# A change to a kernel

A Trainium2 kernel in raw Bass. Each change is traced through the code before it is run; then its result is given, and at the end why.

## The inputs

From the reference program:

~~~python
kernel_name = 'mk_flamingo_gated_d1_seqx_r4_503bc7'
~~~

The reference program's inputs, by name, type and shape:

~~~text
x: float32 [16, 256, 256]
ctx_1024: float32 [16, 120, 256]
g_xattn: float32 [1]
g_ffn: float32 [1]
L0_xattn_fm_w: float32 [16, 16]
L0_xattn_fm_b: float32 [16]
L0_xattn_fc_w: float32 [256, 512]
L0_xattn_fc_b: float32 [256]
L0_ffn_gate_query: float32 [16, 256]
L0_ffn_log_temp: float32 []
L0_ffn_w1: float32 [16, 256, 1024]
L0_ffn_b1: float32 [16, 1024]
L0_ffn_w2: float32 [16, 1024, 256]
L0_ffn_b2: float32 [16, 256]
~~~

## The kernel

This version passes the check below. Parts that the changes do not touch are left out, as marked.

~~~python
from contextlib import ExitStack
import numpy as np
import concourse.bass as bass
from concourse import mybir
F32 = mybir.dt.float32
F32R = mybir.dt.float32r
I32 = mybir.dt.int32
U32 = mybir.dt.uint32
ALU = mybir.AluOpType
ACT = mybir.ActivationFunctionType
AX = mybir.AxisListType.X
P = 128
B, N, D = 16, 256, 256
KC = 120
HEADS, HD = 16, 16
EXP = 2 * HD
HG = P // EXP
G = HEADS // HG
T = N // P
KD = D // P
UNITS = T * G
E, FF = 16, 1024
M = FF // P
CAP = int(512 * 2.0 / E)
HB = 8
SINKHORN = 6
EPS = 1e-5
SCALE = 1.0 / 16.0
class Arena:
    def __init__(self, nc, start, end):
        self.nc, self.at, self.end = nc, start, end
    def take(self, name, shape, dt=F32):
        size = 4 * int(np.prod(shape[1:]))
        size += -size % 32
        assert self.at + size <= self.end, (name, self.at + size, self.end)
# ... lines 36 to 67 stand in the diff
    with eng.Fori(2, B - 2, 2) as i:
        body(i, 0)
        body(i + 1, 1)
    body(B - 2, 0)
    body(B - 1, 1)
def attention(nc, dram, keep, arena):
    with ExitStack() as ctx:
        sb = arena.take
        def ps(name):
            return ctx.enter_context(nc.psum_tensor(name, [P, 512], F32))
        def sem(name):
            return ctx.enter_context(nc.semaphore(name))
        ident, x2_all, logits = keep["ident"], keep["x2_all"], keep["logits"]
        block_w = sb("block_w", [P, 2, P])
        sign = sb("sign", [P, 1])
        sign_bits = sb("sign_bits", [P, 1], I32)
        bias_b = sb("bias_b", [P, 1])
        sign_bias = sb("sign_bias", [P, 1])
        head_mask = sb("head_mask", [P, HG])
        fc_w = sb("fc_w", [P, G, D])
        fc_bias = sb("fc_bias", [P, D])
        gate_in = sb("gate_in", [P, 2])
        tanh_x = sb("tanh_x", [P, 1])
        log_temp = sb("log_temp", [P, 1])
        inv_temp = sb("inv_temp", [P, 1])
        router_w = sb("router_w", [P, KD, E])
        neg_half = sb("neg_half", [P, T])
        eps = sb("eps", [P, T])
        x_in = [sb(f"x_in{p}", [P, T, D]) for p in range(2)]
        ctx_in = [sb(f"ctx_in{p}", [KC, D]) for p in range(2)]
        x_bias = [sb(f"x_bias{p}", [P, T, D]) for p in range(2)]
        feat = [sb(f"feat{p}", [P, G, N + KC]) for p in range(2)]
        k_block = [sb(f"k_block{p}", [P, G, HG * KC]) for p in range(2)]
        v_one = [sb(f"v_one{p}", [KC, HEADS, EXP + 1]) for p in range(2)]
        x1_out = [sb(f"x1_out{p}", [P, T, D]) for p in range(2)]
        stat1 = sb("stat1", [P, T, 6])
        mean_var1 = sb("mean_var1", [P, T, 2])
        var_eps1 = sb("var_eps1", [P, T])
        rstd1 = sb("rstd1", [P, T])
        xn = sb("xn", [P, T, D])
        xnT = sb("xnT", [P, KD, N])
        cT = sb("cT", [P, KD, KC])
        row_max = [sb(f"row_max{i}", [P, HG]) for i in range(2)]
        prob = [sb(f"prob{i}", [P, HG * KC]) for i in range(4)]
        probT = [sb(f"probT{i}", [KC, HG * P]) for i in range(2)]
        recip = [sb(f"recip{i}", [P, HG]) for i in range(2)]
        attn = [sb(f"attn{t}", [P, G * P]) for t in range(T)]
        attnT = sb("attnT", [P, G * P])
        stat2 = sb("stat2", [P, 6])
        mean_var2 = [sb(f"mean_var2{t}", [P, 2]) for t in range(T)]
        var_eps2 = sb("var_eps2", [P, 1])
        rstd2 = [sb(f"rstd2{t}", [P, 1]) for t in range(T)]
        x2 = [sb(f"x2{t}", [P, D]) for t in range(T)]
        x2T = sb("x2T", [P, KD * P])
        score_ps = [ps(f"score_ps{i}") for i in range(2)]
        probT_ps = [ps(f"probT_ps{i}") for i in range(2)]
        value_ps = [ps(f"value_ps{i}") for i in range(2)]
        bank_a = ps("bank_a")
        bank_b = ps("bank_b")
        weights_in = sem("weights_in")
        zeroed = sem("zeroed")
        blocks_in = sem("blocks_in")
        made = sem("made")
        masks_made = sem("masks_made")
        dve_const = sem("dve_const")
        act_const = sem("act_const")
        x_loaded = [sem(f"x_loaded{p}") for p in range(2)]
        x1_stored = [sem(f"x1_stored{p}") for p in range(2)]
        stats1_raw, stats1_done = sem("stats1_raw"), sem("stats1_done")
        var1_done, rstd1_done, xn_done = sem("var1_done"), sem("rstd1_done"), sem("xn_done")
        x_bias_done = sem("x_bias_done")
        k_block_done = sem("k_block_done")
        a_filled, a_emptied = sem("a_filled"), sem("a_emptied")
        b_filled, b_emptied = sem("b_filled"), sem("b_emptied")
        scored, max_done, shifted, exp_done = sem("scored"), sem("max_done"), sem("shifted"), sem("exp_done")
        turned, turned_out = sem("turned"), sem("turned_out")
        valued, recip_done, normed = sem("valued"), sem("recip_done"), sem("normed")
        x1_done, stats2_raw, stats2_done = sem("x1_done"), sem("stats2_raw"), sem("stats2_done")
        var2_done, rstd2_done, x2_done, x2_kept = sem("var2_done"), sem("rstd2_done"), sem("x2_done"), sem("x2_kept")
        block = ctx.enter_context(nc.Block())
        @block.sync
        def _(sp):
            def load(b, p):
# ... lines 151 to 158 stand in the diff
            def store(b, p):
                sp.wait_ge(x1_done, T * b + T)
                sp.dma_start(dram["x1"][bass.ds(b * P, P), :], x1_out[p][:, :, :].rearrange("p t d -> p (t d)")
                             ).then_inc(x1_stored[p], 16)
            load(0, 0)
            sp.wait_ge(zeroed, 1)
            for j in range(2 * HG):
                sp.dma_start(block_w[HD * j:HD * j + HD, j // HG, EXP * (j % HG):EXP * (j % HG) + EXP]
                             .rearrange("d (s e) -> d s e", s=2),
                             dram["fm_wT"].rearrange("d (s e) -> d s e", s=1).to_broadcast([HD, 2, HD])
                             ).then_inc(blocks_in, 16)
                sp.dma_start(bias_b[HD * j:HD * j + HD, :], dram["fm_b"]).then_inc(blocks_in, 16)
            load(1, 1)
            sp.dma_start(gate_in[:, 0:1], dram["g_xattn"].partition_broadcast(P)).then_inc(weights_in, 16)
            sp.dma_start(gate_in[:, 1:2], dram["g_ffn"].partition_broadcast(P)).then_inc(weights_in, 16)
            sp.dma_start(log_temp[:, :], dram["log_temp"].partition_broadcast(P)).then_inc(weights_in, 16)
            sp.dma_start(fc_bias[:, :], dram["fc_b"].partition_broadcast(P)).then_inc(weights_in, 16)
            sp.dma_start(fc_w[:, :, :], dram["fc_wT"].rearrange("(g p) d -> p g d", p=P)).then_inc(weights_in, 16)
            sp.dma_start(router_w[:, :, :], dram["gate_queryT"].rearrange("(k p) e -> p k e", p=P)
                         ).then_inc(weights_in, 16)
            load(2, 0)
            load(3, 1)
            store(0, 0)
            with sp.Fori(2, B - 3, 2) as i:
                load(i + 2, 0)
                store(i - 1, 1)
                load(i + 3, 1)
                store(i, 0)
            for b in range(B - 3, B):
                store(b, b % 2)
            for p in range(2):
                sp.wait_ge(x1_stored[p], 16 * B // 2)
        @block.gpsimd
        def _(pool):
            pool.memset(block_w[:, :, :], 0.0).then_inc(zeroed, 1)
            pool.memset(ident[:, :], 0.0).then_inc(zeroed, 1)
            pool.wait_ge(zeroed, 2)
            pool.affine_select(out=ident[:, :], in_=ident[:, :], compare_op=ALU.not_equal, fill=1.0, base=0,
                               pattern=[[-1, P]], channel_multiplier=1).then_inc(made, 1)
            pool.iota(sign_bits[:, :], [[0, 1]], base=0, channel_multiplier=1).then_inc(made, 1)
            pool.memset(eps[:, :], EPS).then_inc(zeroed, 1)
            pool.memset(neg_half[:, :], -0.5).then_inc(made, 1)
            pool.wait_ge(made, 3)
            pool.wait_ge(zeroed, 3)
            def inv_std1(b):
                pool.wait_ge(stats1_done, b + 1)
                pool.tensor_tensor(var_eps1[:, :], mean_var1[:, :, 1], eps[:, 0:T], ALU.add).then_inc(var1_done, 1)
                pool.wait_ge(var1_done, b + 1)
                pool.tensor_tensor(rstd1[:, :], var_eps1[:, :], neg_half[:, 0:T], ALU.pow).then_inc(rstd1_done, 1)
            def inv_std2(b, t):
                n = T * b + t + 1
                pool.wait_ge(stats2_done, n)
                pool.tensor_tensor(var_eps2[:, :], mean_var2[t][:, 1:2], eps[:, 0:1], ALU.add).then_inc(var2_done, 1)
                pool.wait_ge(var2_done, n)
                pool.tensor_tensor(rstd2[t][:, :], var_eps2[:, :], neg_half[:, 0:1], ALU.pow).then_inc(rstd2_done, 1)
            def add_bias(b, p):
                pool.wait_ge(x_loaded[p], 16 * b + 32 - 16 * p)
                if not (isinstance(b, int) and b < 2):
                    pool.wait_ge(x1_done, T * (b - 1))
# ... lines 218 to 226 stand in the diff
                    k_block[p][:, g, :].rearrange("p (h k) -> p h k", h=HG),
                    feat[p][:, g, N:].rearrange("p (h k) -> p h k", h=1).to_broadcast([P, HG, KC]),
                    head_mask[:, :].rearrange("p (h k) -> p h k", k=1).to_broadcast([P, HG, KC]),
                    ALU.mult).then_inc(k_block_done, 1)
            def keep_x2(b, t):
                pool.wait_ge(x2_done, T * b + t + 1)
                pool.tensor_copy(x2_all[:, bass.ds(T * b + t, 1), :], x2[t][:, :].rearrange("p (a d) -> p a d", a=1)
                                 ).then_inc(x2_kept, 1)
            inv_std1(0)
# ... lines 236 to 264 stand in the diff
            act.activation(tanh_x[:, :], gate_in[:, 0:1], ACT.Tanh).then_inc(act_const, 1)
            act.activation(keep["tanh_f"][:, :], gate_in[:, 1:2], ACT.Tanh)
            act.preload_act_table_set("natural_log_exp_and_others")
            act.activation(inv_temp[:, :], log_temp[:, :], ACT.Exp, scale=-1.0).then_inc(act_const, 1)
            act.wait_ge(dve_const, 2)
            def exponent(s, b):
                u = UNITS * b + s
                act.wait_ge(shifted, u + 1)
                act.activation(prob[s % 4][:, :], prob[s % 4][:, :], ACT.Exp, scale=SCALE).then_inc(exp_done, 1)
            def copy_turned(s, b):
                u = UNITS * b + s
                act.wait_ge(turned, u + 1)
# ... lines 277 to 284 stand in the diff
                    ins = act.activation(xnT[:, :, :].rearrange("p k c -> p (k c)"), bank_a[:, :], ACT.Copy)
                elif step == "z":
                    ins = act.activation(feat[q][:, part, :], bank_a[:, 0:N + KC], ACT.Exp,
                                         bias=sign_bias[:, :], scale=sign[:, :])
                elif step == "oT":
                    ins = act.activation(attnT[:, :], bank_a[:, :], ACT.Copy)
# ... lines 291 to 315 stand in the diff
                u, g, t = UNITS * b + s, s % G, s // G
                if not (isinstance(b, int) and u < 2):
                    pe.wait_ge(shifted, u - 1)
                if t == 0:
                    pe.wait_ge(k_block_done, G * b + g + 1)
                pe.matmul(score_ps[s % 2][:, 0:HG * KC], feat[p][:, g, t * P:t * P + P], k_block[p][:, g, :],
                          start=True, stop=True).then_inc(scored, 1)
            def turn(s, b):
                u = UNITS * b + s
                pe.wait_ge(exp_done, u + 1)
                if not (isinstance(b, int) and u < 2):
                    pe.wait_ge(turned_out, u - 1)
                for h in range(HG):
                    ins = pe.transpose(probT_ps[s % 2][0:KC, h * P:h * P + P],
                                       prob[s % 4][:, h * KC:h * KC + KC], ident[:, :])
                ins.then_inc(turned, 1)
            def values(s, b, p):
                u, g = UNITS * b + s, s % G
                pe.wait_ge(turned_out, u + 1)
# ... lines 335 to 350 stand in the diff
                    pe.wait_ge(x_loaded[q], 16 * b + 32 - 16 * q)
                    for k in range(KD):
                        ins = pe.transpose(bank_a[:, k * KC:k * KC + KC], ctx_in[q][:, k * P:k * P + P],
                                           ident[0:KC, 0:KC])
                elif step == "xnT":
                    pe.wait_ge(xn_done, b + 1)
                    for k in range(KD):
                        for t in range(T):
                            ins = pe.transpose(bank_a[:, k * N + t * P:k * N + t * P + P],
                                               xn[:, t, k * P:k * P + P], ident[:, :])
                elif step == "z":
                    k, w = part // 2, part % 2
                    pe.matmul(bank_a[:, 0:N], block_w[:, w, :], xnT[:, k, :], start=True, stop=True)
                    ins = pe.matmul(bank_a[:, N:N + KC], block_w[:, w, :], cT[:, k, :], start=True, stop=True)
                elif step == "oT":
                    pe.wait_ge(normed, UNITS * b + G * (part + 1))
                    for g in range(G):
                        ins = pe.transpose(bank_a[:, g * P:g * P + P], attn[part][:, g * P:g * P + P], ident[:, :])
                else:
                    pe.wait_ge(x2_done, T * b + part + 1)
# ... lines 371 to 392 stand in the diff
                ins.then_inc(b_filled, 1)
            pe.wait_ge(made, 3)
# ... lines 395 to 403 stand in the diff
                first, last = isinstance(b, int) and b == 0, isinstance(b, int) and b == B - 1
                for s in range(UNITS):
                    if s < UNITS - 2:
# ... lines 407 to 432 stand in the diff
            dve.wait_ge(masks_made, 1)
            for h in range(HG):
                dve.memset(head_mask[EXP * h:EXP * h + EXP, h:h + 1], 1.0).then_inc(masks_made, 1)
            for p in range(2):
                dve.memset(v_one[p][:, :, EXP:EXP + 1], 1.0).then_inc(masks_made, 1)
            dve.wait_ge(made, 3)
            dve.tensor_scalar(sign_bits[:, :], sign_bits[:, :], 4, 1, ALU.logical_shift_right, ALU.bitwise_and
                              ).then_inc(stats1_raw, 1)
            dve.wait_ge(stats1_raw, 1)
            dve.tensor_scalar(sign[:, :], sign_bits[:, :], -2.0, 1.0, ALU.mult, ALU.add).then_inc(dve_const, 1)
            dve.wait_ge(dve_const, 1)
            dve.wait_ge(blocks_in, 2 * HG * 2 * 16)
            dve.tensor_tensor(sign_bias[:, :], bias_b[:, :], sign[:, :], ALU.mult).then_inc(dve_const, 1)
            dve.wait_ge(act_const, 2)
            dve.wait_ge(weights_in, 6 * 16)
            dve.tensor_scalar(fc_bias[:, :], fc_bias[:, :], tanh_x[:, 0:1], None, ALU.mult).then_inc(dve_const, 1)
            def stats(b, p):
                dve.wait_ge(x_loaded[p], 16 * b + 32 - 16 * p)
                for t in range(T):
                    dve.bn_stats(stat1[:, t, :], x_in[p][:, t, :]).then_inc(stats1_raw, 1)
                dve.wait_ge(stats1_raw, 1 + T * b + T)
                dve.memset(keep["spare_dve"][:, :], 0.0)
                for t in range(T):
                    ins = dve.bn_aggr(mean_var1[:, t, :], stat1[:, t, :])
                ins.then_inc(stats1_done, 1)
            def norm_x(b, p):
                dve.wait_ge(rstd1_done, b + 1)
                for t in range(T):
                    ins = dve.tensor_scalar(xn[:, t, :], x_in[p][:, t, :], mean_var1[:, t, 0:1], rstd1[:, t:t + 1],
                                            ALU.subtract, ALU.mult)
                ins.then_inc(xn_done, 1)
            def shift(s, b):
                u = UNITS * b + s
                tile = score_ps[s % 2][:, 0:HG * KC].rearrange("p (h k) -> p h k", h=HG)
                dve.wait_ge(scored, u + 1)
                dve.tensor_reduce(row_max[s % 2][:, :], tile, AX, ALU.max).then_inc(max_done, 1)
                dve.wait_ge(max_done, u + 1)
                if not (isinstance(b, int) and u < 4):
                    dve.wait_ge(turned, u - 3)
                dve.tensor_tensor(prob[s % 4][:, :].rearrange("p (h k) -> p h k", h=HG), tile,
                                  row_max[s % 2][:, :].rearrange("p (h k) -> p h k", k=1).to_broadcast([P, HG, KC]),
                                  ALU.subtract).then_inc(shifted, 1)
            def normalise(s, b):
                u, g, t = UNITS * b + s, s % G, s // G
                tile = value_ps[s % 2][:, 0:HG * (EXP + 1)].rearrange("p (h e) -> p h e", h=HG)
                dve.wait_ge(valued, u + 1)
                dve.reciprocal(recip[s % 2][:, :].rearrange("p (h k) -> p h k", k=1), tile[:, :, EXP:EXP + 1]
                               ).then_inc(recip_done, 1)
                dve.wait_ge(recip_done, u + 1)
# ... lines 482 to 490 stand in the diff
                elif step == "logits":
                    dve.tensor_scalar(logits[:, part, bass.ds(b, 1), :],
                                      bank_b[:, 0:E].rearrange("p (a e) -> p a e", a=1), inv_temp[:, 0:1], None,
                                      ALU.mult).then_inc(b_emptied, 1)
                else:
                    n = T * b + part + 1
                    dve.wait_ge(x_bias_done, b + 1)
                    if part == 0 and not (isinstance(b, int) and b < 2):
# ... lines 499 to 505 stand in the diff
                    dve.bn_aggr(mean_var2[part][:, :], stat2[:, :]).then_inc(stats2_done, 1)
            def norm_x2(b, t, q):
                n = T * b + t + 1
# ... lines 509 to 520 stand in the diff
                for s in range(UNITS):
                    if s < UNITS - 1:
# ... lines 523 to 550 stand in the diff
            return [arena.take(f"{name}{h}", shape, dt) for h in range(2)]
        def sem(name):
            return ctx.enter_context(nc.semaphore(name))
        ident, logits = keep["ident"], keep["logits"]
        slot_index, slot_gate = keep["slot_index"], keep["slot_gate"]
        Q = T * HB
        over_e = sb2("over_e", [P, Q, E])
        over_e_max = sb2("over_e_max", [P, Q])
        over_e_exp = sb2("over_e_exp", [P, Q, E])
        over_e_sum = sb2("over_e_sum", [P, Q])
        over_e_log = sb2("over_e_log", [P, Q])
        over_e_out = sb2("over_e_out", [P, Q, E])
        neg_max = sb2("neg_max", [P, 1])
        over_n_exp = sb2("over_n_exp", [P, N])
        over_n_sum = sb2("over_n_sum", [P, 1])
        over_n_log = sb2("over_n_log", [P, 1])
        over_n = sb2("over_n", [P, N])
        affinity = sb2("affinity", [P, N])
        top = sb2("top", [P, CAP])
        top_at = sb2("top_at", [P, CAP], U32)
        top_twice = sb2("top_twice", [P, 2, CAP])
        at_twice = sb2("at_twice", [P, 2, CAP])
        to_n_ps = [ctx.enter_context(nc.psum_tensor(f"to_n_ps{h}", [P, 512], F32)) for h in range(2)]
        to_e_ps = [ctx.enter_context(nc.psum_tensor(f"to_e_ps{h}", [P, 512], F32)) for h in range(2)]
        slot_ps = [ctx.enter_context(nc.psum_tensor(f"slot_ps{h}", [P, 512], F32)) for h in range(2)]
        e_max, e_shift, e_exp, e_sum, e_log, e_done = (sem("e_" + n) for n in ("max", "shift", "exp", "sum", "log", "done"))
        in_n, n_max, n_exp, n_log, n_done, in_e = (sem(n) for n in ("in_n", "n_max", "n_exp", "n_log", "n_done", "in_e"))
        gates_done, topped, listed, slots_turned, slots_kept, index_out = (
            sem(n) for n in ("gates_done", "topped", "listed", "slots_turned", "slots_kept", "index_out"))
        block = ctx.enter_context(nc.Block())
        def groups(tile):
            return tile.rearrange("p (q e) -> p q e", e=E)
        def wide(small):
            return small.rearrange("p (q e) -> p q e", e=1).to_broadcast([P, Q, E])
        def over_rounds(eng, body):
            body(0)
            with eng.Fori(1, SINKHORN, 1) as i:
                body(i)
        @block.vector
        def _(dve):
            def body(i):
                for h in range(2):
                    n = 2 * i + h + 1
                    if isinstance(i, int):
                        for t in range(T):
                            ins = dve.tensor_reduce(over_e_max[h][:, HB * t:HB * t + HB],
                                                    logits[:, t, HB * h:HB * h + HB, :], AX, ALU.max)
                        ins.then_inc(e_max, 1)
                        dve.wait_ge(e_max, n)
                        for t in range(T):
                            ins = dve.tensor_tensor(
                                over_e[h][:, HB * t:HB * t + HB, :], logits[:, t, HB * h:HB * h + HB, :],
                                wide(over_e_max[h][:, :])[:, HB * t:HB * t + HB, :], ALU.subtract)
                        ins.then_inc(e_shift, 1)
# ... lines 605 to 631 left out
            steps = 0
            dve.wait_ge(gates_done, 2)
            for r in range(CAP // 8):
                eight = slice(8 * r, 8 * r + 8)
                for h in range(2):
                    if r > 0:
                        dve.wait_ge(topped, steps - 1)
                    dve.max(top[h][:, eight], affinity[h][:, :]).then_inc(topped, 1)
                    steps += 1
                for h in range(2):
                    dve.wait_ge(topped, steps - 1 + h)
# ... lines 643 to 645 left out
                steps += 2
            dve.wait_ge(topped, steps)
# ... lines 648 to 652 left out
            for h in range(2):
                dve.wait_ge(slots_turned, h + 1)
                for k, table in enumerate((slot_index, slot_gate)):
# ... lines 656 to 662 left out
        def _(act):
# ... lines 664 to 682 left out
        def _(pe):
# ... lines 684 to 696 left out
            for h in range(2):
                pe.wait_ge(listed, 2 * h + 2)
                for k, twice in enumerate((at_twice, top_twice)):
# ... lines 700 to 703 left out
        def _(sp):
# ... lines 705 to 709 left out
def gather(nc, dram, keep, arena):
    with ExitStack() as ctx:
# ... lines 712 to 727 left out
        def early(b):
            return isinstance(b, int) and b < 2
# ... lines 730 to 736 left out
        def _(pool):
# ... lines 738 to 740 left out
        def _(sp):
# ... lines 742 to 748 left out
        def _(act):
            def body(b, p):
# ... lines 751 to 753 left out
                if not (isinstance(b, int) and b == 0):
# ... lines 755 to 764 left out
        def _(dve):
            dve.wait_ge(numbered, 1)
            def body(b, p):
# ... lines 768 to 777 left out
                if not (isinstance(b, int) and b == 0):
# ... lines 779 to 788 left out
        def _(pe):
            def body(b, p):
                pe.wait_ge(picked, b + 1)
                pe.wait_ge(lo_done, b + 1)
                for k in range(KD):
                    for c, out in enumerate((out_act, out_dve)):
                        if not early(b):
                            pe.wait_ge(out, KD * (b - 2) + k + 1)
                        for n, (t, part) in enumerate((t, part) for t in range(T) for part in (x_hi, x_lo)):
# ... lines 798 to 801 left out
def experts(nc, dram, keep, arena):
    with ExitStack() as ctx:
# ... lines 804 to 840 left out
        def is0(e):
            return isinstance(e, int) and e == 0
        @block.sync
        def _(sp):
# ... lines 845 to 856 left out
        def _(pool):
# ... lines 858 to 864 left out
        def _(act):
# ... lines 866 to 872 left out
            def body(e):
                for k in range(STEPS):
                    if k < 3 and not is0(e):
                        split_w_hi(e, M - 3 + k)
                    if k >= M + 3 and not (isinstance(e, int) and e == E - 1):
# ... lines 878 to 892 left out
        def _(dve):
# ... lines 894 to 936 left out
            def body(e):
                for k in range(STEPS):
# ... lines 939 to 951 left out
                    if not (isinstance(e, int) and e == E - 1):
# ... lines 953 to 962 left out
        def _(pe):
            def hidden_step(e, k):
# ... lines 965 to 971 left out
                for n, (d, w, x) in enumerate((d, w, x) for d in range(KD)
# ... lines 973 to 976 left out
            def out_step(e, k):
# ... lines 978 to 981 left out
                for t in range(TS):
                    for n, (x, w) in enumerate(((h_hi, w_hi), (h_hi, w_lo), (h_lo, w_hi))):
# ... lines 984 to 998 left out
def scatter(nc, dram, keep, arena):
    with ExitStack() as ctx:
# ... lines 1001 to 1024 left out
        def is0(j):
            return isinstance(j, int) and j == 0
# ... lines 1027 to 1029 left out
        def _(pool):
# ... lines 1031 to 1041 left out
        def _(sp):
# ... lines 1043 to 1064 left out
        def _(act):
# ... lines 1066 to 1072 left out
        def _(dve):
# ... lines 1074 to 1099 left out
        def _(pe):
            def body(j, p):
                for v in range(2):
                    pe.wait_ge(placed, 2 * j + v + 1)
                    pe.wait_ge(split_done, 2 * j + v + 1)
                    if v == 0 and not (isinstance(j, int) and j < 2):
                        pe.wait_ge(out_ready, j - 1)
                    for e in range(EH):
                        for n, part in enumerate((out_hi, out_lo)):
# ... lines 1109 to 1114 left out
def flamingo_layer(nc, dram):
# ... lines 1116 to 1130 left out
    keep["logits"] = phase3.take("logits", [P, T, B, E])
# ... lines 1132 to 1167 left out
~~~

## The check

Each version is built for the chip and then run in the instruction-level simulator with its race detector on. The run must end, and the outputs must be finite and agree with the reference within bounds. A version can fail by a data race, a semaphore race, a deadlock, NaN or inf, wrong values, a read of memory that it has not written, or a refusal by the build. The simulator fills memory that was never written with NaN and refuses most reads of bytes that still belong to an earlier tile.

## Change 1, to the kernel above

~~~diff
--- before.py
+++ after.py
@@ -36,32 +36,32 @@
         tensor = self.nc.alloc_sbuf_tensor_at(name, shape, dt, offset=self.at)
         self.at += size
         return tensor
-A_STEPS = [(0, "x2T", 0, -1), (1, "cT", 0, 1), (1, "oT", 1, -1), (2, "xnT", 0, 1), (3, "z", 0, 1), (4, "z", 1, 1),
-           (5, "z", 2, 1), (5, "oT", 0, 0), (6, "z", 3, 1), (6, "x2T", 1, -1)]
-B_STEPS = [(1, "logits", 0, -1), (3, "fc", 1, -1), (6, "fc", 0, 0), (7, "logits", 1, -1), (7, "v", 0, 1)]
-def kept(steps, b):
-    if not isinstance(b, int):
+A_STEPS = [(0, "cT", 0, 1), (2, "oT", 1, -1), (2, "xnT", 0, 1), (3, "z", 0, 1), (3, "x2T", 0, -1), (4, "z", 1, 1),
+           (5, "z", 2, 1), (6, "x2T", 1, -1), (6, "z", 3, 1), (7, "oT", 0, 0)]
+B_STEPS = [(0, "fc", 0, -1), (3, "fc", 1, -1), (4, "logits", 0, -1), (6, "logits", 1, -1), (7, "v", 0, 1)]
+A_PROLOGUE = [("cT", 0), ("xnT", 0), ("z", 0), ("z", 1), ("z", 2), ("z", 3)]
+B_PROLOGUE = [("v", 0)]
+def kept(steps, home):
+    if not isinstance(home, int):
         return steps
-    return [s for s in steps if 0 <= b + s[3] < B and (b < B or s[3] < 0)]
-def order_in(steps, prologue, b, step, part, offset):
-    names = [s[1:] for s in kept(steps, b)]
-    if isinstance(b, int) and b == 0:
-        before = prologue
+    return [s for s in steps if 0 <= home + s[3] < B and (home < B or s[3] < 0)]
+def in_slot(steps, home, slot):
+    return [s[1:] for s in kept(steps, home) if s[0] == slot]
+def uses_before(steps, prologue, step, part, b):
+    offset = next(s[3] for s in steps if s[1:3] == (step, part))
+    home = b - offset
+    if isinstance(home, int) and home < 0:
+        return prologue.index((step, part))
+    before = len(prologue)
+    if isinstance(home, int):
+        before += sum(len(kept(steps, h)) for h in range(home))
     else:
-        before = prologue + len(kept(steps, 0)) + len(steps) * (b - 1)
-        if isinstance(b, int) and b == B:
-            before = prologue + len(kept(steps, 0)) + len(steps) * (B - 2) + len(kept(steps, B - 1))
-    return before + names.index((step, part, offset))
-A_PROLOGUE = ["cT", "xnT", "z0", "z1", "z2", "z3"]
-B_PROLOGUE = ["v"]
-def use_a(b, step, part, offset):
-    if b is None:
-        return A_PROLOGUE.index(step if step != "z" else f"z{part}")
-    return order_in(A_STEPS, len(A_PROLOGUE), b, step, part, offset)
-def use_b(b, step, part, offset):
-    if b is None:
-        return 0
-    return order_in(B_STEPS, len(B_PROLOGUE), b, step, part, offset)
+        before += len(kept(steps, 0)) + len(steps) * (home - 1)
+    return before + [s[1:3] for s in kept(steps, home)].index((step, part))
+def use_a(step, part, b):
+    return uses_before(A_STEPS, A_PROLOGUE, step, part, b)
+def use_b(step, part, b):
+    return uses_before(B_STEPS, B_PROLOGUE, step, part, b)
 def over_batches(eng, body):
     body(0, 0)
     body(1, 1)
@@ -151,8 +151,7 @@
                 if not (isinstance(b, int) and b < 2):
                     sp.wait_ge(xn_done, b - 1)
                     sp.wait_ge(x_bias_done, b - 1)
-                    home, first = (None, 0) if isinstance(b, int) and b == 2 else (b - 3, 1)
-                    sp.wait_ge(a_filled, use_a(home, "cT", 0, first) + 1)
+                    sp.wait_ge(a_filled, use_a("cT", 0, b - 2) + 1)
                 sp.dma_start(x_in[p][:, :, :], dram["x"][bass.ds(b * N, N), :].rearrange("(t p) d -> p t d", p=P)
                              ).then_inc(x_loaded[p], 16)
                 sp.dma_start(ctx_in[p][:, :], dram["ctx"][bass.ds(b * KC, KC), :]).then_inc(x_loaded[p], 16)
@@ -218,9 +217,8 @@
                 for t in range(T):
                     ins = pool.tensor_tensor(x_bias[p][:, t, :], x_in[p][:, t, :], fc_bias[:, :], ALU.add)
                 ins.then_inc(x_bias_done, 1)
-            def block_keys(b, p, g, home):
-                n = use_a(home, "z", g, 1)
-                pool.wait_ge(a_emptied, n + 1)
+            def block_keys(b, p, g):
+                pool.wait_ge(a_emptied, use_a("z", g, b) + 1)
                 if not (isinstance(b, int) and b < 2):
                     pool.wait_ge(scored, UNITS * (b - 1))
                 pool.tensor_tensor(
@@ -236,29 +234,30 @@
             pool.wait_ge(dve_const, 3)
             add_bias(0, 0)
             for g in range(G):
-                block_keys(0, 0, g, None)
+                block_keys(0, 0, g)
             def batch(b, p):
                 first, last = isinstance(b, int) and b == 0, isinstance(b, int) and b == B - 1
+                if not last:
+                    inv_std1(b + 1)
                 if not first:
+                    inv_std2(b - 1, 0)
                     keep_x2(b - 1, 0)
                 if not last:
-                    inv_std1(b + 1)
-                if not last:
-                    block_keys(b + 1, 1 - p, 0, b)
+                    for g in range(2):
+                        block_keys(b + 1, 1 - p, g)
                 if not first:
                     inv_std2(b - 1, 1)
                 if not last:
-                    for g in range(1, G):
-                        block_keys(b + 1, 1 - p, g, b)
+                    block_keys(b + 1, 1 - p, 2)
                 if not first:
                     keep_x2(b - 1, 1)
-                inv_std2(b, 0)
                 if not last:
+                    block_keys(b + 1, 1 - p, 3)
                     add_bias(b + 1, 1 - p)
             over_batches(pool, batch)
-            keep_x2(B - 1, 0)
-            inv_std2(B - 1, 1)
-            keep_x2(B - 1, 1)
+            for t in range(T):
+                inv_std2(B - 1, t)
+                keep_x2(B - 1, t)
         @block.scalar
         def _(act):
             act.wait_ge(weights_in, 6 * 16)
@@ -277,8 +276,8 @@
                 if not (isinstance(b, int) and u < 2):
                     act.wait_ge(valued, u - 1)
                 act.activation(probT[s % 2][:, :], probT_ps[s % 2][0:KC, :], ACT.Copy).then_inc(turned_out, 1)
-            def empty_a(home, q, step, part, offset):
-                act.wait_ge(a_filled, use_a(home, step, part, offset) + 1)
+            def empty_a(step, part, b, q):
+                act.wait_ge(a_filled, use_a(step, part, b) + 1)
                 if step == "cT":
                     ins = act.activation(cT[:, :, :].rearrange("p k c -> p (k c)"), bank_a[:, 0:KD * KC], ACT.Copy)
                 elif step == "xnT":
@@ -291,25 +290,24 @@
                 else:
                     ins = act.activation(x2T[:, :], bank_a[:, 0:KD * P], ACT.Copy)
                 ins.then_inc(a_emptied, 1)
-            for step, part in (("cT", 0), ("xnT", 0), ("z", 0), ("z", 1), ("z", 2), ("z", 3)):
-                empty_a(None, 0, step, part, 1)
+            for step, part in A_PROLOGUE:
+                empty_a(step, part, 0, 0)
             exponent(0, 0)
             def batch(b, p):
                 for s in range(UNITS):
+                    steps = in_slot(A_STEPS, b, s)
+                    for step, part, offset in steps[:1]:
+                        empty_a(step, part, b + offset, (p + offset) % 2)
                     if s < UNITS - 1:
                         exponent(s + 1, b)
                     elif not (isinstance(b, int) and b == B - 1):
                         exponent(0, b + 1)
-                    steps = [x for x in kept(A_STEPS, b) if x[0] == s]
-                    for n, (_, step, part, offset) in enumerate(steps):
-                        if n == 1:
-                            copy_turned(s, b)
-                        empty_a(b, (p + offset) % 2, step, part, offset)
-                    if len(steps) < 2:
-                        copy_turned(s, b)
+                    copy_turned(s, b)
+                    for step, part, offset in steps[1:]:
+                        empty_a(step, part, b + offset, (p + offset) % 2)
             over_batches(act, batch)
-            for _, step, part, offset in kept(A_STEPS, B):
-                empty_a(B, 1, step, part, offset)
+            for _, step, part, _ in kept(A_STEPS, B):
+                empty_a(step, part, B - 1, 1)
         @block.tensor
         def _(pe):
             def scores(s, b, p):
@@ -335,16 +333,14 @@
                 if not (isinstance(b, int) and u < 2):
                     pe.wait_ge(normed, u - 1)
                 if s == 0:
-                    home = None if isinstance(b, int) and b == 0 else b - 1
-                    pe.wait_ge(b_emptied, use_b(home, "v", 0, 1) + 1)
+                    pe.wait_ge(b_emptied, use_b("v", 0, b) + 1)
                 for h in range(HG):
                     ins = pe.matmul(value_ps[s % 2][:, h * (EXP + 1):(h + 1) * (EXP + 1)],
                                     probT[s % 2][:, h * P:h * P + P], v_one[p][:, HG * g + h, :],
                                     start=True, stop=True)
                 ins.then_inc(valued, 1)
-            def fill_a(home, step, part, b, q):
-                offset = 1 if home is None else {"x2T": -1, "cT": 1, "xnT": 1, "z": 1, "oT": -part}[step]
-                n = use_a(home, step, part, offset)
+            def fill_a(step, part, b, q):
+                n = use_a(step, part, b)
                 if not (isinstance(n, int) and n == 0):
                     pe.wait_ge(a_emptied, n)
                 if step == "cT":
@@ -371,22 +367,21 @@
                     for k in range(KD):
                         ins = pe.transpose(bank_a[:, k * P:k * P + P], x2[part][:, k * P:k * P + P], ident[:, :])
                 ins.then_inc(a_filled, 1)
-            def fill_b(home, step, part, b, q, a_home):
-                offset = 1 if home is None else {"v": 1, "logits": -1, "fc": -part}[step]
-                n = use_b(home, step, part, offset)
+            def fill_b(step, part, b, q):
+                n = use_b(step, part, b)
                 if not (isinstance(n, int) and n == 0):
                     pe.wait_ge(b_emptied, n)
                 if step == "v":
-                    pe.wait_ge(a_emptied, use_a(a_home, "z", G - 1, 1) + 1)
+                    pe.wait_ge(a_emptied, use_a("z", G - 1, b) + 1)
                     for g in range(G):
                         ins = pe.transpose(bank_b[0:KC, g * P:g * P + P], feat[q][:, g, N:], ident[:, :])
                 elif step == "fc":
-                    pe.wait_ge(a_emptied, use_a(a_home, "oT", part, -part) + 1)
+                    pe.wait_ge(a_emptied, use_a("oT", part, b) + 1)
                     for g in range(G):
                         ins = pe.matmul(bank_b[:, 0:D], attnT[:, g * P:g * P + P], fc_w[:, g, :],
                                         start=(g == 0), stop=(g == G - 1))
                 else:
-                    pe.wait_ge(a_emptied, use_a(a_home, "x2T", part, -1) + 1)
+                    pe.wait_ge(a_emptied, use_a("x2T", part, b) + 1)
                     for k in range(KD):
                         ins = pe.matmul(bank_b[:, 0:E], x2T[:, k * P:k * P + P], router_w[:, k, :],
                                         start=(k == 0), stop=(k == KD - 1))
@@ -395,9 +390,9 @@
             pe.wait_ge(masks_made, 1 + HG + 2)
             pe.wait_ge(blocks_in, 2 * HG * 2 * 16)
             pe.wait_ge(weights_in, 6 * 16)
-            for step, part in (("cT", 0), ("xnT", 0), ("z", 0), ("z", 1), ("z", 2), ("z", 3)):
-                fill_a(None, step, part, 0, 0)
-            fill_b(None, "v", 0, 0, 0, None)
+            for step, part in A_PROLOGUE:
+                fill_a(step, part, 0, 0)
+            fill_b("v", 0, 0, 0)
             scores(0, 0, 0)
             scores(1, 0, 0)
             def batch(b, p):
@@ -407,26 +402,25 @@
                         scores(s + 2, b, p)
                     elif not last:
                         scores(s + 2 - UNITS, b + 1, 1 - p)
-                    steps = [x for x in kept(A_STEPS, b) if x[0] == s]
-                    for n, (_, step, part, offset) in enumerate(steps[:1]):
-                        fill_a(b, step, part, b + offset, (p + offset) % 2)
+                    steps = in_slot(A_STEPS, b, s)
+                    for step, part, offset in steps[:1]:
+                        fill_a(step, part, b + offset, (p + offset) % 2)
                     turn(s, b)
                     if s > 0:
                         values(s - 1, b, p)
                     elif not first:
                         values(UNITS - 1, b - 1, 1 - p)
-                    for _, step, part, offset in [x for x in kept(B_STEPS, b) if x[0] == s]:
-                        fill_b(b, step, part, b + offset, (p + offset) % 2, b)
-                    for _, step, part, offset in steps[1:]:
-                        fill_a(b, step, part, b + offset, (p + offset) % 2)
+                    for step, part, offset in in_slot(B_STEPS, b, s):
+                        fill_b(step, part, b + offset, (p + offset) % 2)
+                    for step, part, offset in steps[1:]:
+                        fill_a(step, part, b + offset, (p + offset) % 2)
             over_batches(pe, batch)
             values(UNITS - 1, B - 1, 1)
-            for _, step, part, offset in kept(A_STEPS, B):
-                fill_a(B, step, part, B - 1, 1)
-                if step == "x2T":
-                    fill_b(B, "logits", part, B - 1, 1, B)
-                else:
-                    fill_b(B, "fc", part, B - 1, 1, B)
+            for s in range(UNITS):
+                for step, part, _ in in_slot(A_STEPS, B, s):
+                    fill_a(step, part, B - 1, 1)
+                for step, part, _ in in_slot(B_STEPS, B, s):
+                    fill_b(step, part, B - 1, 1)
         @block.vector
         def _(dve):
             dve.memset(head_mask[:, :], 0.0).then_inc(masks_made, 1)
@@ -482,9 +476,8 @@
                 dve.tensor_tensor(attn[t][:, g * P:g * P + P].rearrange("p (h e) -> p h e", h=HG), tile[:, :, 0:EXP],
                                   recip[s % 2][:, :].rearrange("p (h k) -> p h k", k=1).to_broadcast([P, HG, EXP]),
                                   ALU.mult).then_inc(normed, 1)
-            def empty_b(home, step, part, b, q):
-                offset = 1 if home is None else {"v": 1, "logits": -1, "fc": -part}[step]
-                dve.wait_ge(b_filled, use_b(home, step, part, offset) + 1)
+            def empty_b(step, part, b, q):
+                dve.wait_ge(b_filled, use_b(step, part, b) + 1)
                 if step == "v":
                     dve.tensor_copy(v_one[q][:, :, 0:EXP], bank_b[0:KC, :].rearrange("p (h e) -> p h e", e=EXP)
                                     ).then_inc(b_emptied, 1)
@@ -499,7 +492,7 @@
                         dve.wait_ge(x1_stored[q], 8 * b - 8 * q)
                     dve.scalar_tensor_tensor(x1_out[q][:, part, :], bank_b[:, 0:D], tanh_x[:, 0:1],
                                              x_bias[q][:, part, :], ALU.mult, ALU.add).then_inc(b_emptied, 1)
-                    dve.wait_ge(b_emptied, use_b(home, step, part, offset) + 1)
+                    dve.wait_ge(b_emptied, use_b(step, part, b) + 1)
                     dve.bn_stats(stat2[:, :], x1_out[q][:, part, :]).then_inc(x1_done, 1)
                     dve.wait_ge(x1_done, n)
                     dve.memset(keep["spare_dve"][:, :], 0.0)
@@ -509,12 +502,12 @@
                 dve.wait_ge(rstd2_done, n)
                 if not (isinstance(b, int) and b == 0):
                     dve.wait_ge(x2_kept, n - T)
-                    dve.wait_ge(a_filled, use_a(b, "x2T", t, -1) + 1)
+                    dve.wait_ge(a_filled, use_a("x2T", t, b - 1) + 1)
                 dve.tensor_scalar(x2[t][:, :], x1_out[q][:, t, :], mean_var2[t][:, 0:1], rstd2[t][:, 0:1],
                                   ALU.subtract, ALU.mult).then_inc(x2_done, 1)
             stats(0, 0)
             norm_x(0, 0)
-            empty_b(None, "v", 0, 0, 0)
+            empty_b("v", 0, 0, 0)
             shift(0, 0)
             def batch(b, p):
                 first, last = isinstance(b, int) and b == 0, isinstance(b, int) and b == B - 1
@@ -523,28 +516,29 @@
                         shift(s + 1, b)
                     elif not last:
                         shift(0, b + 1)
-                    if s > 0:
-                        normalise(s - 1, b)
+                    for step, part, offset in in_slot(B_STEPS, b, s - 1):
+                        empty_b(step, part, b + offset, (p + offset) % 2)
+                    if s == 0 and not first:
+                        empty_b("v", 0, b, p)
+                    if s > 1:
+                        normalise(s - 2, b)
                     elif not first:
-                        normalise(UNITS - 1, b - 1)
-                    for _, step, part, offset in [x for x in kept(B_STEPS, b) if x[0] == s]:
-                        empty_b(b, step, part, b + offset, (p + offset) % 2)
+                        normalise(UNITS + s - 2, b - 1)
                     if s == 0 and not last:
                         stats(b + 1, 1 - p)
                     if s == 1 and not last:
                         norm_x(b + 1, 1 - p)
-                    if s == 4 and not first:
+                    if s == 2 and not first:
+                        norm_x2(b - 1, 0, 1 - p)
+                    if s == 5 and not first:
                         norm_x2(b - 1, 1, 1 - p)
-                    if s == 7:
-                        norm_x2(b, 0, p)
             over_batches(dve, batch)
+            normalise(UNITS - 2, B - 1)
             normalise(UNITS - 1, B - 1)
-            for _, step, part, offset in kept(A_STEPS, B):
-                if step == "x2T":
-                    empty_b(B, "logits", part, B - 1, 1)
-                else:
-                    empty_b(B, "fc", part, B - 1, 1)
-                    norm_x2(B - 1, 1, 1)
+            for _, step, part, _ in kept(B_STEPS, B):
+                empty_b(step, part, B - 1, 1)
+                if step == "fc":
+                    norm_x2(B - 1, part, 1)
 def route(nc, dram, keep, arena):
     with ExitStack() as ctx:
         def sb2(name, shape, dt=F32):
~~~

### Trace

1. The hunks in order.
 - The step tables are reordered and `uses_before` computes use numbers for `bank_a` and `bank_b`.
 - SP `load` uses the new `cT` number.
 - Pool: `block_keys` changes its number, and `batch` reorders `inv_std1`, `inv_std2`, `keep_x2` and `block_keys`.
 - ACT: the first A step of a slot is emptied before `exponent`, the others after `copy_turned`.
 - PE: `fill_a`/`fill_b` take no home, and the tail runs by slot.
 - DVE: B steps are emptied one slot later, `normalise` lags two units, `norm_x2` moves to slots 2 and 5, and there is a new tail.
 - No tensor, shape or semaphore is added.

2. Numbering, A. G=4, UNITS=8, B=16. Home 0 keeps cT, xnT, z0..z3, oT0 (7 uses). Homes 1..14 keep 10. Home 15 keeps oT1, x2T0, x2T1, oT0 (4). Home 16 keeps oT1, x2T0, x2T1 (3). With a prologue of 6, home 1 starts at 13 and home 2 at 23. The symbolic form, 6+7+10*(home-1), gives 23 for home 2. Home 14, an int, gives 6+7+130=143, and the formula gives the same.

3. Numbering, B. Home 0 keeps only v; homes 1..14 keep 5; home 15 keeps 4; home 16 keeps fc0, fc1, logits0, logits1. Is a symbolic home ever below 1? In SP, `use_a("cT", 0, b - 2)` with b=i+2, i=2 has home 1. `values` with b=2 has home 1. `norm_x2(b-1)` at i=2 asks x2T of batch 0, home 1, which exists. The formula holds everywhere it is used.

4. Do all engines follow list order? The tables are sorted by slot. PE and ACT take `steps[:1]`, then `steps[1:]`. DVE empties slot s-1 at s=1..7, and v (slot 7) at s=0 of the next batch, before fc0 at s=1. Order: v, fc0, fc1, logits0, logits1, as filled. Closed.

5. Main pipeline at a middle slot s. `shift(s+1)` needs scored(s+1), from PE slot s-1, and `turned` ≥ u-3 for its own u. PE `scores(s+2)` needs shift(s), from DVE slot s-1. `values(s-1)` waits `normed` for unit s-3, which DVE does in slot s-1 (`normalise(s - 2, b)` there). `normalise(s-2)` needs `values(s-2)`, PE slot s-1. The added lag fits two value banks without a cycle, and each bank is rewritten only after its `normed`.

6. A steps, home b.
 - Slot 0: cT needs oT0 emptied (ACT slot 7 earlier) and load(b+1).
 - Slot 2: oT1 waits `normed` 8b, given by `normalise(UNITS + s - 2, b - 1)` at s=1. Its DVE predecessors need only the fc0 fill of PE slot 0 and the values of unit 7, also PE slot 0. xnT needs `norm_x(b+1)`, DVE slot 1.
 - Slot 3: z0, then x2T0, which needs `norm_x2(b-1,0)` at DVE slot 2.
 - Slot 6: x2T1 needs DVE slot 5.
 - Slot 7: oT0 needs `normed` 8b+4; unit 3 is normalised at DVE slot 5.
 No cycle here.

7. Does emptying A before `exponent` lock ACT? ACT at slot s waits for a fill that PE issues before `turn(s)`, whose exp was issued by ACT in slot s-1. The z1 fill in slot 4 needs x2T0 emptied, last on ACT in slot 3. Each needed action is earlier.

8. Pool, batch b: inv_std1(b+1) needs DVE slot 0; inv_std2(b-1,0) needs fc0 at DVE slot 1; keep needs DVE slot 2; keys 0 and 1 need z0, z1 (ACT slots 3, 4); inv_std2(b-1,1) needs fc1, DVE slot 4; keys 2 needs z2; keep needs DVE slot 5; keys 3 needs z3, ACT slot 6. PE asks keys 0 at slot 6, keys 1 at slot 7, and keys 2 and 3 at slots 0 and 1 of the next batch. DVE's `norm_x2` at slot 5 needs Pool past keys 1, whose z1 is in slot 4. `add_bias(b+1)` waits `x1_done` 2b, reached at DVE slot 4. It closes.

9. Reuse of `attn` and `attnT`. attn[0] of batch b+1 is first written after `valued` for unit 0, issued on PE in slot 1 after oT0 of b in slot 7. attn[1] is written after values(4), PE slot 5, after oT1 in slot 2. attnT: fc0 reads it at PE slot 0; ACT overwrites it only after `a_filled` of oT1, slot 2. The Trainium skill states that matmuls complete in program order, so that increment covers fc0. fc1 at slot 3 precedes the next oT0.

10. x2T: logits0 at PE slot 4 precedes the x2T1 fill, slot 6; logits1 follows x2T1's emptying and precedes the next x2T0. x2[t] is overwritten after `x2_kept` and the prior x2T fill. xnT, cT and feat are rewritten after `a_filled` increments that PE issues behind the last readers. Pool's older reads of feat are covered by `k_block_done`, awaited by PE's scores.

11. v_one: v for b+1 is filled in slot 7, after values(7,b-1) in slot 0, and DVE writes v_one behind that fill. Values(0,b+1), PE slot 1, waits `b_emptied`, given at DVE slot 0. The fc0 fill in slot 0 waits the same emptying, before any wait of DVE on PE's later work.

12. x1_out: fc0 is now called with b=i-1. At i=2 it waits `x1_stored[1]` ≥ 8*1-8 = 0, which holds; at batch 2 it is 16, the store of batch 0. x_bias of b was made in Pool batch b-1, and its overwrite waits `x1_done`. SP's load(i+3) precedes store(i) and needs the bias of i+1 from Pool batch i, while store(i) is next needed at home i+3. The rstd2, mean_var2 and stat2 reuses follow stats2_done/rstd2_done order, each part once per batch.

13. Bank conflicts: each fill waits the count of all earlier emptyings and each emptying waits its own fill, so PE never writes `bank_a` or `bank_b` beside a reader. The Trainium skill's PSUM page makes such overlap an error; the counters exclude it.

14. First and last trips. Home 0: slot 2 starts with xnT and slot 6 with z3 on both PE and ACT. Home 15: slot 3 starts with x2T0, available from DVE slot 2. Tail on PE: fc0, oT1, x2T0, fc1, logits0, x2T1, logits1. DVE: normalise 6 and 7, fc0, norm_x2(0), fc1, norm_x2(1), logits0, logits1. x2T0 needs norm_x2(15,0), which needs only fc0 and Pool's inv_std2(15,0). ACT empties oT1, x2T0, x2T1 in that order. All terminate.

15. Nothing found fails. The riskiest new access is the delayed fc0 beside oT1 on attnT, closed by `act.wait_ge(a_filled, use_a(step, part, b) + 1)` and PE order. The new schedule is expected to end with the same values.

Verdict before the run: it passes the check (chance of passing: 90 in 100).

### Result

The version passed the check.

## Why change 1 passed

A near version deadlocked:

~~~text
DeadlockException: Deadlock detected!
simulate(): machine quiescent with 15 timeline(s) still parked — deadlock:
  Core 0: PE waits for ACT, ACT waits for PE.
  The program has branches, so an instruction said to be still to come may never run.
  Core 0: PE is stuck at I-2287 (Matmult, kernel.py:386): a_emptied (Sem119) is 159 and must be >= 160. ACT I-995 (Activation, kernel.py:291) would add 1, but ACT is stuck at it.
  Core 0: ACT is stuck at I-995 (Activation, kernel.py:291): a_filled (Sem118) is 159 and must be >= 160. PE I-2292 (Matmult, kernel.py:368) would add 1, but comes 4 instructions after I-2287, where PE is stuck.
[cut]
~~~

From that version to this one:

~~~diff
--- before.py
+++ after.py
@@ -418,8 +418,8 @@
             values(UNITS - 1, B - 1, 1)
             for s in range(UNITS):
-                for step, part, offset in in_slot(B_STEPS, B, s):
+                for step, part, _ in in_slot(A_STEPS, B, s):
+                    fill_a(step, part, B - 1, 1)
+                for step, part, _ in in_slot(B_STEPS, B, s):
                     fill_b(step, part, B - 1, 1)
-                for step, part, offset in in_slot(A_STEPS, B, s):
-                    fill_a(step, part, B - 1, 1)
         @block.vector
         def _(dve):
~~~

The place where it could most easily have broken is the PE tail. There `fill_b` for logits waits `pe.wait_ge(a_emptied, use_a("x2T", part, b) + 1)`, so the x2T1 fill must be issued first.

Uses of `bank_a` are 6 in the prologue, 7 in home 0, 140 in homes 1 to 14, 4 in home 15 and 3 in home 16, 160 in all. x2T1 of batch 15 is index 159, so logits1 needs `a_emptied` at 160. ACT adds that increment only after `a_filled` is 160, which comes from the x2T1 fill. Both steps sit in slot 6. In the passing version the loop over `in_slot(A_STEPS, B, s)` stands before the loop over `in_slot(B_STEPS, B, s)`.

The near version swaps those loops. Its message fits: PE at I-2287 sees `a_emptied` at 159 and must have 160, ACT I-995 sees `a_filled` at 159, and the increment it lacks belongs to I-2292, behind I-2287 on PE. Slots 3 and 4 survive the swap, since, of the `bank_a` emptyings, fc1 waits for oT1's (slot 2) and logits0 for x2T0's (slot 3).

The deciding rule comes from the code and the message: a wait must not precede, on its own queue, the instruction that its increment depends on. In `batch`, x2T1 is in `steps[:1]`, filled before the B steps.

The trace in hindsight. The forecast was right. Step 14 decided it, with the PE tail order "x2T1, logits1"; it did not compute the 160.

Step 6 is false: "need only the fc0 fill of PE slot 0 and the values of unit 7". DVE slot 1 first runs `shift(2, b)`, which waits `scored` at 8b+3 (also PE slot 0), and fc0 waits `x_bias_done`.

Step 14 is false: "needs only fc0 and Pool's inv_std2(15,0)". `norm_x2` also waits `x2_kept` at 31-2 = 29 and `a_filled` for x2T0 of batch 14. These are met earlier, so its end stands.

The simulator pass settles that the check finds no deadlock or race in the reordered pipeline; a chip run is not run. No step rested on left-out lines.

To carry over. When fill steps of two chained banks are moved between slots or a tail is rewritten by slot, check for each slot holding both that the fill whose emptying the other awaits is issued first on that engine, the last trip included.
